# A change to a kernel

A Trainium2 kernel in raw Bass. Each change is traced through the code before it is run; then its result is given, and at the end why.

## The inputs

From the reference program:

~~~python
kernel_name = 'mk_sandwich_d1_jaxref_r4_b49a8e'
~~~

The reference program's inputs, by name, type and shape:

~~~text
L0_attn_input_tensor: float32 [8, 1024, 256]
L0_attn_Wx: float32 [512, 256]
L0_attn_Wz: float32 [512, 256]
L0_attn_conv_w: float32 [512, 1, 4]
L0_attn_conv_b: float32 [512]
L0_attn_Wb: float32 [512, 512]
L0_attn_Wc: float32 [512, 512]
L0_attn_Wdt: float32 [8, 512]
L0_attn_b_dt: float32 [8]
L0_attn_log_a: float32 [8]
L0_attn_d_param: float32 [8]
L0_attn_gn_w: float32 [512]
L0_attn_gn_b: float32 [512]
L0_attn_Wout: float32 [256, 512]
L0_ffn_w1: float32 [1024, 256]
L0_ffn_b1: float32 [1024]
L0_ffn_w2: float32 [256, 1024]
L0_ffn_b2: float32 [256]
~~~

## The kernel

This version passes the check below. Parts that the changes do not touch are left out, as marked.

~~~python
from contextlib import ExitStack
import concourse.bass as bass
from concourse import mybir
F32 = mybir.dt.float32
F16 = mybir.dt.float16
ALU = mybir.AluOpType
ACT = mybir.ActivationFunctionType
AX_X = mybir.AxisListType.X
AX_XY = mybir.AxisListType.XY
P = 128
NB, T, D = 8, 1024, 256
INNER, HEADS, HD, NS = 512, 8, 64, 64
TAPS = 4
FF = 1024
EPS = 1e-5
BLK = 512
NJ = T // BLK
NQ = BLK // P
KD = D // P
KI = INNER // P
HP = P // HD
# ... lines 22 to 24 left out
SW = 256.0
SX = 256.0
# ... lines 27 to 47 left out
def latest(*counts):
    return [c for c in counts if not any(d[0] is c[0] and d.rest > c.rest for d in counts)]
class Signal:
    def __init__(self, sem, each, step=1):
        self.sem, self.each, self.step = sem, each, step
    def count(self, t, n):
        return Count(self.sem, t.b, self.each * self.step, ((t.d + 1) * self.each + n) * self.step)
    def prime(self, eng):
        eng.sem_inc(self.sem, self.each * self.step)
class Ring:
# ... lines 58 to 61 left out
        for n, key in enumerate(keys):
# ... lines 63 to 68 left out
    def bank(self, key):
        return self.tensors[self.place[key][0]]
    def full_sem(self, key):
        return self.full_sems[self.place[key][0]]
    def full(self, t, key):
        k, m = self.place[key]
        if self.freed is not None:
            return Count(self.full_sems[k], 0, 0, self.once[k] + m + 1)
        return Count(self.full_sems[k], t.b, self.each[k], self.once[k] + (t.d + 1) * self.each[k] + m + 1)
    def empty(self, t, key):
        k, m = self.place[key]
        if m == 0 and self.freed is not None:
            return self.freed[k]
        of = self.last_use(k) if m == 0 else [x for x in self.keys if self.place[x] == (k, m - 1)][0]
        signal, n = self.read[of]
        if t is None:
            return signal, n
        return signal.count(t.ago(1) if m == 0 else t, n)
# ... lines 87 to 91 left out
def turn_steps(first, last):
    def own(*keys):
        return [("own", *k) for k in keys]
    def tail(*keys):
        return [("tail", *k) for k in keys]
    def weights(*keys):
        return [("own", "weights", *k) for k in keys] if first else []
    steps = []
    for j in range(NJ):
# ... lines 101 to 118 left out
        else:
            steps += own(("xi", 1, 0), ("xi", 1, 1), ("conv", 1, 0), ("head_stat", 0, 1))
            steps += own(("xi", 1, 2), ("conv", 1, 1), ("xi", 1, 3), ("z", 1, 0), ("z_in", 1, 0))
            steps += own(("silu", 1, 0), ("conv", 1, 2), ("z", 1, 1), ("z_in", 1, 1), ("silu", 1, 1), ("xs_hi", 1, 0), ("xs", 1, 0))
            steps += own(("conv", 1, 3), ("z", 1, 2), ("z_in", 1, 2), ("silu", 1, 2), ("xs_hi", 1, 1), ("xs", 1, 1))
            steps += own(("z", 1, 3), ("z_in", 1, 3), ("silu", 1, 3), ("xs_hi", 1, 2), ("xs", 1, 2), ("xs_hi", 1, 3), ("xs", 1, 3))
            steps += tail(("Wo", 1, 0), ("Wo", 1, 1)) + own(("load_u", 0))
        if j == 0:
            steps += weights(("Wdt", 0))
# ... lines 128 to 134 stand in the diff
            steps += weights(("Wc", 0), ("Wc", 1))
        steps += own(("B", j, 2)) + tail(("ff_norm", j))
        if j == 0:
            steps += weights(("Wc", 2), ("Wc", 3))
        steps += own(("B", j, 3))
        steps += tail(("gate", 1, 0), ("gate", 1, 1)) if j == 0 else []
        who, nj = ("next", 0) if j else ("own", 1)
        steps += own(("C", j, 0)) + tail(("uT", j)) + own(("cums", j), ("roles", j), ("skip", j), ("C", j, 1))
# ... lines 143 to 148 left out
        if j == 0:
            steps += weights(("w2", 2), ("w2", 3), ("alpha2", 0))
        steps += own(("sums", j)) + tail(("H", j, 2), ("H", j, 3))
        norm, xT = [(who, "in_norm", nj)], [(who, "xT", nj), (who, "load", nj)]
        steps += own(("decays", j), ("ends", j, 0), ("front", j, 0)) + tail(("H", j, 4), ("H", j, 5))
        if j == 0:
            steps += weights(("w1", 0), ("w1", 1))
# ... lines 156 to 162 stand in the diff
        steps += own(("carry", j, 2), ("back", j, 2))
        steps += tail(("gated", 1, 0)) if j == 0 else []
        steps += [(who, "conv", nj, 0, 0, 2)] if j else []
        steps += tail(("end_stat", j)) + own(("carry", j, 3)) + tail(("end_root", j), ("end_norm", j, 0), ("end_norm", j, 1))
        steps += [(who, "silu_table")] + own(("back", j, 3))
        steps += tail(("gated", 1, 1)) if j == 0 else []
# ... lines 169 to 173 left out
    steps = [("silu_table",), ("in_stat", 0), ("in_norm", 0), ("weights", "Wx", 0), ("weights", "Wx", 1)]
# ... lines 175 to 178 left out
    steps = [("load_u", NJ - 1), ("head_stat", NJ - 1, 1), ("gn_sum",), ("gn_mean",), ("gn_root",), ("gn_fold",)]
# ... lines 180 to 186 left out
def mamba_sandwich_kernel(nc, x, Wx, Wz, conv_w, conv_b, Wb, Wc, Wdt, b_dt, log_a, d_param, gn_w, gn_b,
                          Wout, w1, b1, w2, b2, out):
    ctx = ExitStack()
    with ctx:
        def sb(name, shape, dt=F32):
            return ctx.enter_context(nc.sbuf_tensor(name, shape, dt))
        def sem(name):
            return ctx.enter_context(nc.semaphore(name))
        ident = sb("ident", [P, P])
        upto = sb("upto", [P, P])
        after = sb("after", [P, P])
# ... lines 198 to 210 left out
        WxT = [sb(f"WxT{i}", [P, KD, INNER], F16) for i in range(2)]
        WzT = [sb(f"WzT{i}", [P, KD, INNER], F16) for i in range(2)]
# ... lines 213 to 228 left out
        gnb = vectors[:, (TAPS + 2) * KI:(TAPS + 3) * KI]
        b1_col = vectors[:, (TAPS + 3) * KI:(TAPS + 3) * KI + KF]
        last_tap = sb("last_tap", [P, KI])
        skip = sb("skip", [P, KI])
        bdt_row = sb("bdt_row", [P, HEADS])
        a_row = sb("a_row", [P, HEADS])
        table_in = sb("table_in", [P, 1])
# ... lines 236 to 245 stand in the diff
        CT = sb("CT", [P, KI, BLK])
        def small(name, dt=F32):
            return sb(name, [P, NQ, HEADS], dt)
        v_dt, abs_v, exp_v, one_e, e_back, e_rest, log_u = (small(n) for n in (
            "v_dt", "abs_v", "exp_v", "one_e", "e_back", "e_rest", "log_u"))
        dt_raw = small("dt_raw")
        dt_t = small("dt_t")
# ... lines 253 to 266 left out
        xdt = [sb(f"xdt{r}", [P, HEADS, HD]) for r in range(2)]
# ... lines 268 to 271 left out
        LNS = ("in", "mid", "ff", "end")
# ... lines 273 to 309 left out
        for who, kind, *key in opening_steps() + turn_steps(True, False):
            if kind == "weights" and key[0] not in ("rows", "alpha1", "ready"):
                turns.append(tuple(key))
        def uses(kind, *at):
# ... lines 314 to 320 stand in the diff
                return [("S", *at, g) for g in range(HP)]
            if kind == "carry":
                return [("St", *at), *[("Y", *at, p) for p in range(HP)]]
            if kind == "uP":
                return [("uP", *at, k) for k in range(KD)]
# ... lines 326 to 332 left out
        in_keys.sort(key=lambda key: (key[1], ("xi", "cums", "sums").index(key[0]), key))
# ... lines 334 to 339 left out
        for n, key in enumerate(turns):
# ... lines 341 to 356 left out
        def full(t, key):
            return ring_of(t, key).full(t, key)
        def empty(t, key):
            return ring_of(t, key).empty(t, key)
        def bank(t, key):
            return ring_of(t, key).bank(key)
        def full_sem(t, key):
            return ring_of(t, key).full_sem(key)
# ... lines 365 to 380 left out
        NCH = NJ * NQ
        x_in = [Signal(sem(f"x_in{j}"), 1, step=16) for j in range(NJ)]
        u_in = [Signal(sem(f"u_in{j}"), 1, step=16) for j in range(NJ)]
        stored = [Signal(sem(f"stored{j}"), 1, step=16) for j in range(NJ)]
        ln_stats = {w: Signal(sem(f"ln_stats_{w}"), NJ * NQ) for w in LNS}
        ln_moments = {w: Signal(sem(f"ln_moments_{w}"), NJ * NQ) for w in LNS}
        ln_eps = {w: Signal(sem(f"ln_eps_{w}"), NJ) for w in LNS}
        ln_rstd = {w: Signal(sem(f"ln_rstd_{w}"), NJ) for w in LNS}
        ln_shifts = {w: Signal(sem(f"ln_shifts_{w}"), NJ) for w in ln_shift}
# ... lines 390 to 395 stand in the diff
        first_hi = sem("first_hi")
        first_lo = sem("first_lo")
        halo = Signal(sem("halo"), NJ)
        xi_out = Signal(sem("xi_out"), NJ * KI)
        tap_out = Signal(sem("tap_out"), NJ * KI)
        conv_out = Signal(sem("conv_out"), NJ * KI * (TAPS - 1))
# ... lines 402 to 404 left out
        sh_hi = Signal(sem("sh_hi"), NJ * KI)
        sh_lo = Signal(sem("sh_lo"), NJ * KI)
        B_out = Signal(sem("B_out"), NJ * KI)
        C_out = Signal(sem("C_out"), NJ * KI)
# ... lines 409 to 419 left out
        seg_exp = Signal(sem("seg_exp"), NCH * HP)
        mt_out = Signal(sem("mt_out"), NCH * HP)
        xdt_out = Signal(sem("xdt_out"), NCH)
        xdw_out = Signal(sem("xdw_out"), NCH)
        bt_out = Signal(sem("bt_out"), NCH)
        E_out = Signal(sem("E_out"), NCH)
# ... lines 426 to 429 left out
        st_out = Signal(sem("st_out"), NCH)
        yT_out = Signal(sem("yT_out"), NCH * HP)
# ... lines 432 to 444 left out
        un_lo = Signal(sem("un_lo"), NJ)
        uh_hi = Signal(sem("uh_hi"), NJ, step=16)
        uh_lo = Signal(sem("uh_lo"), NJ, step=16)
# ... lines 448 to 455 left out
        def ffn_buffer(t, j):
            return xt[0] if isinstance(t.b, int) and (t.b + t.d, j) == (NB - 1, NJ - 1) else y2
        x_v = x.rearrange("b (j q p) d -> b j p q d", j=NJ, p=P)
        out_v = out.rearrange("b (j q p) d -> b j p q d", j=NJ, p=P)
# ... lines 460 to 465 stand in the diff
            return v.rearrange("p q (k d) -> p k q d", k=KD)
        def first_bank(k):
            return psum[2 + k]
        def after_last_input(t):
            return isinstance(t.b, int) and t.b + t.d == NB - 1
        def conv_sum(j, c):
            return ahead if j == c == 0 else xs[:, c, :]
        def ch(j, q):
            return j * NQ + q
# ... lines 475 to 483 left out
        def per_head(ap):
            return ap[:, :, None].to_broadcast([P, HEADS, HD])
        def heads(ap):
            return ap.rearrange("p (h n) -> p h n", h=HEADS)
        def before_block(t, j):
            return (t.ago(1), NJ - 1) if j == 0 else (t, j - 1)
        def two_before(t, n):
            m = (n - 2) % NCH
            return (t.ago(1) if n < 2 else t), m // NQ, m % NQ
# ... lines 493 to 504 left out
        for j in range(NJ):
            for k in range(KD):
                read[("uP", j, k)] = uh_lo, j + 1
            for c in range(KI):
                for name, signal in (("xi", tap_out), ("z", z_read), ("B", B_out), ("C", C_out)):
                    read[(name, j, c)] = signal, j * KI + c + 1
            read[("dt", j)] = dt_step, j * DT + 1
            read[("cums", j)] = cum_split, j + 1
# ... lines 513 to 519 stand in the diff
                    read[("seg", j, q, g)] = seg_exp, n * HP + g + 1
                    read[("S", j, q, g)] = mt_out, n * HP + g + 1
                    read[("Y", j, q, g)] = yT_out, n * HP + g + 1
            for f in range(KF):
                read[("H", j, f)] = hf_out, j * KF + f + 1
# ... lines 525 to 535 left out
        def all_batches(eng, handlers):
            run(opening_steps() + turn_steps(True, False), 0, handlers)
            for b in range(1, NB - 1):
                run(turn_steps(False, False), b, handlers)
            run(turn_steps(False, True), NB - 1, handlers)
            run(last_tail(), NB, handlers)
        block = ctx.enter_context(nc.Block())
        @block.sync
        def _(sp):
            def load(name, dst, src):
                sp.dma_start(dst, src).then_inc(arrived[name], 16)
            def load_turned(name, dst, src):
                load(name, dst[:, 0::2, :], src[:, 0::2, :])
                for g in range(HP):
                    load(name, dst[g * NS:(g + 1) * NS, 1::2, :], src[(1 - g) * NS:(2 - g) * NS, 1::2, :])
# ... lines 551 to 557 stand in the diff
            def load_x(t, j):
                if not opening(t):
                    sp.wait_ge(*xn_lo.count(t.ago(1), j + 1))
                sp.dma_start(xt[j][:, :, :], rows(x_v, t, j)).then_inc(x_in[j].sem, 16)
            def load_u(t, j):
                sp.wait_ge(*stored[j].count(t.ago(1), 1))
                sp.dma_start(u[j][:, :, :], rows(x_v, t, j)).then_inc(u_in[j].sem, 16)
            def store(t, j):
                sp.wait_ge(*o_out.count(t, (j + 1) * NQ))
                sp.dma_start(rows(out_v, t, j), u[j][:, :, :]).then_inc(stored[j].sem, 16)
# ... lines 568 to 591 left out
            def first_turn(t, k):
                if k == KD - 1:
                    sp.sem_inc(xh_hi.sem, xh_hi.step)
                    sp.sem_inc(xh_lo.sem, xh_lo.step)
            def turn_input(t, j):
                p, pj = before_block(t, j)
                sp.wait_ge(*full(p, ("z", pj, KI - 1)))
                sp.wait_ge(*xn_hi.count(t, (j + 1) * NQ))
                sp.dma_start_transpose(turned_out(xh[0]), turn[0][:, :, :, :].rearrange("p k q d -> p (k q d)")).then_inc(xh_hi.sem, 16)
                sp.wait_ge(*xn_lo.count(t, j + 1))
                sp.dma_start_transpose(turned_out(xh[1]), turn[1][:, :, :, :].rearrange("p k q d -> p (k q d)")).then_inc(xh_lo.sem, 16)
            def turn_middle(t, j):
                p, pj = before_block(t, j)
                sp.wait_ge(*full(p, ("H", pj, KF - 1)))
                sp.wait_ge(*un_hi.count(t, (j + 1) * NQ))
# ... lines 607 to 612 stand in the diff
            def load_middle(t, j):
                if t.number():
                    load_u(t, j)
            def weights(t, name, k):
                if name == "ready":
                    sp.wait_ge(act_set, ACT_SETUP)
# ... lines 619 to 625 stand in the diff
        @block.gpsimd
        def _(pool):
            for t, v in ((ident, 0.0), (upto, 1.0), (after, 1.0), (ones, 1.0), (head_mean, 0.0), (power, -0.5)):
                pool.memset(t[:, :], v).then_inc(masks_zero, 1)
            for v in past:
# ... lines 631 to 648 left out
            def inverse_root(w):
                def step(t, j):
                    pool.wait_ge(*ln_eps[w].count(t, j + 1))
# ... lines 652 to 676 left out
            def gate(t, j, m):
                n = 2 * j + m
                for c in range(KI if j else 0):
                    at = slice(n * BLK // 2, (n + 1) * BLK // 2)
                    pool.wait_ge(*yn_out.count(t, n * KI + c + 1))
                    pool.tensor_tensor(yT[:, c, at], yT[:, c, at], zs[:, c, at], ALU.mult).then_inc(g_late.sem, 1)
            def front(t, j, q):
# ... lines 684 to 692 left out
                s, sj, sq = two_before(t, n)
# ... lines 694 to 702 left out
            def carry(t, j, q):
# ... lines 704 to 711 left out
            def weights(t, name, k):
# ... lines 713 to 734 left out
        def _(act):
# ... lines 736 to 739 left out
            def weights(t, name, k):
# ... lines 741 to 768 left out
            def normal(w, out, v, t, j, i):
                act.wait_ge(*ln_shifts[w].count(t, j + 1))
                nc.scalar.activation(out[:, i, :], v[:, i, :], ACT.Identity, bias=ln_shift[w][:, i:i + 1],
                                     scale=rstd[w][:, i:i + 1]).then_inc(normed[w].sem, 1)
            def normal_high(w, signal, v, t, j, i):
                act.wait_ge(*ln_shifts[w].count(t, j + 1))
                nc.scalar.activation(turn[0][:, :, i, :], v[:, i, :].rearrange("p (k d) -> p k d", k=KD), ACT.Identity,
                                     bias=ln_shift[w][:, i:i + 1], scale=rstd[w][:, i:i + 1]).then_inc(signal.sem, 1)
            def input_norm(t, j):
# ... lines 778 to 780 left out
                act.wait_ge(*conv_out.count(s, (sj + 1) * KI * (TAPS - 1)))
                act.wait_ge(*uh_hi.count(*(t.ago(1), 1) if j else (t.ago(2), NJ)))
# ... lines 783 to 787 left out
            def ff_norm(t, j):
                if not after_last_input(t):
                    act.wait_ge(*conv_out.count(t.ago(-1), (j + 1) * KI * (TAPS - 1)))
                    act.wait_ge(*xh_hi.count(t.ago(-1), j + 1))
# ... lines 792 to 797 left out
                    normal("end", ffn_buffer(t, j), ffn_buffer(t, j), t, j, i)
            def first_turn(t, k):
                act.wait_ge(first_full, k + 1)
                nc.scalar.activation(xh[0][:, k, :], first_bank(k)[:, :], ACT.Copy).then_inc(first_hi, 1)
                if k == KD - 1:
# ... lines 803 to 809 stand in the diff
                s, sj = before_block(t, j)
# ... lines 811 to 816 stand in the diff
                    nc.scalar.activation(xi[:, :, 0:HALO], xi[:, :, BLK:BLK + HALO] if j else no_halo[:, :, :], ACT.Copy)\
                        .then_inc(halo.sem, 1)
                    act.wait_ge(*halo.count(t, j + 1))
                    if opening(t) and j == 0:
                        act.wait_ge(vectors_set, 2)
                act.wait_ge(*full(t, ("xi", j, c)))
                nc.scalar.activation(xi[:, c, HALO:HALO + BLK], bank(t, ("xi", j, c))[:, :], ACT.Copy,
                                     scale=1.0 / SW).then_inc(xi_out.sem, 1)
                if j == c == 0:
                    if not opening(t):
                        act.wait_ge(*full(t.ago(2), ("O", NJ - 1, NQ // 2 - 1)))
                elif c == (0 if j else 1):
                    past_readers(t, j)
                nc.scalar.activation(conv_sum(j, c), bank(t, ("xi", j, c))[:, :], ACT.Identity, bias=conv_bias[:, c:c + 1],
                                     scale=last_tap[:, c:c + 1]).then_inc(tap_out.sem, 1)
            def gate_in(t, j, c):
                if j == 0:
                    s, sj = before_block(t, j)
                    for need in latest(full(t, ("z", j, c)), full(s, ("S", sj, NQ - 1, HP - 1))):
                        act.wait_ge(*need)
                    nc.scalar.activation(BT[:, c, :], bank(t, ("z", j, c))[:, :], ACT.Copy, scale=1.0 / SW)\
                        .then_inc(z_read.sem, 1)
                else:
                    act.wait_ge(*full(t, ("z", j, c)))
                    act.wait_ge(*g_late.count(t.ago(1), 2 * KI))
                    nc.scalar.activation(zs[:, c, j * BLK:(j + 1) * BLK], bank(t, ("z", j, c))[:, :], ACT.Silu,
                                         scale=1.0 / SW).then_inc(z_read.sem, 1)
            def gate_silu(t):
                act.wait_ge(*z_read.count(t, KI))
                act.wait_ge(*g_out.count(t.ago(1), 2 * KI))
                for c in range(KI):
                    nc.scalar.activation(zs[:, c, 0:BLK], BT[:, c, :], ACT.Silu).then_inc(zs_out.sem, 1)
            def x_silu(t, j, c):
                act.wait_ge(*conv_out.count(t, (j * KI + c + 1) * (TAPS - 1)))
                if j == c == 0:
                    past_readers(t, j)
                nc.scalar.activation(xs[:, c, :], conv_sum(j, c), ACT.Silu).then_inc(xs_out.sem, 1)
            def x_high(t, j, c):
                act.wait_ge(*xs_out.count(t, j * KI + c + 1))
# ... lines 856 to 862 stand in the diff
            def step_log(t, j):
                act.wait_ge(*dt_step.count(t, j * DT + 3))
                nc.scalar.activation(log_u[:, :, :], one_e[:, :, :], ACT.Ln).then_inc(dt_act.sem, 1)
            def skip_term(t, j):
                act.wait_ge(*xs_out.count(t, (j + 1) * KI))
                if not opening(t):
                    act.wait_ge(*full(t.ago(1), ("Wo", j, NQ // 2 - 1)))
                for c in range(KI):
                    nc.scalar.activation(yT[:, c, j * BLK:(j + 1) * BLK], xs[:, c, :], ACT.Copy,
                                         scale=skip[:, c:c + 1]).then_inc(skip_out.sem, 1)
            def project_c(t, j, c):
                s, sj = before_block(t, j)
                for need in latest(full(t, ("C", j, c)), full(s, ("S", sj, NQ - 1, HP - 1))):
                    act.wait_ge(*need)
                if c == 0:
                    act.wait_ge(*Cd_out.count(s, (sj + 1) * NQ))
                nc.scalar.activation(CT[:, c, :], bank(t, ("C", j, c))[:, :], ACT.Copy, scale=1.0 / (SW * SX))\
                    .then_inc(C_out.sem, 1)
            def cum_top(t, j):
                s, sj = before_block(t, j)
                act.wait_ge(*full(t, ("cums", j)))
                act.wait_ge(*cum_split.count(s, sj + 1))
                nc.scalar.activation(cum_hi[:, :], bank(t, ("cums", j))[:, 0:P], ACT.Copy).then_inc(cum_high.sem, 1)
            def decay_exp(t, j):
                act.wait_ge(*full(t, ("sums", j)))
# ... lines 888 to 892 left out
            def front(t, j, q):
                n = ch(j, q)
                s, sj, sq = two_before(t, n)
# ... lines 896 to 899 left out
                                         bank(t, ("seg", j, q, g))[:, :], ACT.Exp).then_inc(seg_exp.sem, 1)
                act.wait_ge(*full(t, ("Bt", j, q)))
                nc.scalar.activation(bt[n % 2][:, :], bank(t, ("Bt", j, q))[:, :], ACT.Copy).then_inc(bt_out.sem, 1)
            def ends(t, j, q):
                n = ch(j, q)
                s, sj, sq = two_before(t, n)
                act.wait_ge(*full(t, ("E", j, q)))
                act.wait_ge(*YI_done.count(s, ch(sj, sq) + 1))
                nc.scalar.activation(Cd[n % 2][:, :, :].rearrange("p c t -> p (c t)"), bank(t, ("E", j, q))[:, :],
                                     ACT.Exp).then_inc(E_out.sem, 1)
            def head_normalise(t, j, m):
                act.wait_ge(*gn_step.count(t, 8))
                for c in range(KI):
                    n = 2 * j + m
                    v = yT[:, c, n * BLK // 2:(n + 1) * BLK // 2]
                    nc.scalar.activation(v, v, ACT.Identity, bias=gn_shift[:, c:c + 1],
                                         scale=gn_scale[:, c:c + 1]).then_inc(yn_out.sem, 1)
            def gated_high(t, j, m):
                s, sj = (t, 0) if ring_of(t, ("O", 0, 0)) is not final else (t.ago(1), NJ - 1)
                act.wait_ge(*full(s, ("O", sj, NQ // 2 - 1)))
                for c in range(2 * m, 2 * m + 2 if j else 0):
                    act.wait_ge(*g_late.count(t, KI + c + 1))
                    nc.scalar.activation(yg[j][0][:, c, :], yT[:, c, BLK:T], ACT.Copy, scale=SY).then_inc(yg_hi.sem, 1)
            def turned_high(t, j):
                s, sj = before_block(t, j)
                for k in range(KD):
                    for need in latest(full(t, ("uP", j, k)), full(s, ("H", sj, KF - 1))):
                        act.wait_ge(*need)
                    nc.scalar.activation(uh[0][:, k, :], bank(t, ("uP", j, k))[:, :], ACT.Copy).then_inc(uh_hi.sem, uh_hi.step // KD)
            def hidden(t, j, f):
                act.wait_ge(*full(t, ("H", j, f)))
                act.wait_ge(*hh_lo.count(t, j * KF + f - 1))
                nc.scalar.activation(hf[f % 2][:, :], bank(t, ("H", j, f))[:, :], ACT.Gelu,
                                     bias=b1_col[:, f:f + 1], scale=alpha1[:, f:f + 1]).then_inc(hf_out.sem, 1)
            all_batches(act, {
                "weights": weights, "silu_table": table(ACT.Silu), "gelu_table": table(ACT.Gelu), "in_norm": input_norm, "ff_norm": ff_norm, "end_norm": end_norm, "first_turn": first_turn, "xi": project_x,
                "z_in": gate_in, "z_silu": gate_silu, "silu": x_silu, "xs_hi": x_high, "dt": step_exp,
                "log": step_log, "cums": cum_top, "skip": skip_term, "C": project_c, "decays": decay_exp, "front": front, "ends": ends,
# ... lines 938 to 944 stand in the diff
            def statistics(w, t, j, tile, ready, eps=EPS):
                for i in range(NQ):
                    ready(i)
                    nc.vector.bn_stats(stats[w][:, i, :], tile(i)).then_inc(ln_stats[w].sem, 1)
                dve.wait_ge(*ln_stats[w].count(t, (j + 1) * NQ))
                dve.sem_inc(stats_seen, 1)
                for i in range(NQ):
                    nc.vector.bn_aggr(moments[w][:, i, :], stats[w][:, i, :]).then_inc(ln_moments[w].sem, 1)
                dve.wait_ge(*ln_moments[w].count(t, (j + 1) * NQ))
# ... lines 954 to 957 left out
                nc.vector.tensor_scalar(var_eps[w][:, :], moments[w][:, :, 1], eps, None, ALU.add)\
                    .then_inc(ln_eps[w].sem, 1)
# ... lines 960 to 970 left out
            def first_turn(t, k):
                dve.wait_ge(first_hi, k + 1)
                nc.vector.tensor_tensor(xh[1][:, k, :], first_bank(k)[:, :], xh[0][:, k, :], ALU.subtract).then_inc(first_lo, 1)
                if k == KD - 1:
                    dve.sem_inc(xn_lo.sem, 1)
            def input_low(t, j):
                dve.wait_ge(*uh_lo.count(*(t.ago(1), 1) if j else (t.ago(2), NJ)))
                dve.wait_ge(*xn_made.count(t, (j + 1) * NQ))
                dve.wait_ge(*xn_hi.count(t, (j + 1) * NQ))
                nc.vector.tensor_tensor(turn[1][:, :, :, :], by_feature(xt[j][:, :, :]), turn[0][:, :, :, :], ALU.subtract)\
                    .then_inc(xn_lo.sem, 1)
            def convolve(t, j, c, first=0, end=TAPS - 1):
# ... lines 983 to 985 left out
                for k in range(first, end):
                    if k:
                        dve.wait_ge(*conv_out.count(t, (j * KI + c) * (TAPS - 1) + k))
                    nc.vector.scalar_tensor_tensor(out=conv_sum(j, c), in0=xi[:, c, k:k + BLK], scalar=taps[:, c, k:k + 1],
# ... lines 990 to 996 stand in the diff
                if opening(t) and j == 0:
                    dve.wait_ge(arrived["rows"], 16 * ROWS)
                parts = bank(t, ("dt", j))[:, 0:2 * NQ * HEADS].rearrange("p (q i h) -> p i q h", q=NQ, i=2)
                nc.vector.scalar_tensor_tensor(out=v_dt[:, :, :], in0=parts[:, 1], scalar=1.0 / (SW * SX),
                                               in1=bdt_row[:, None, :].to_broadcast([P, NQ, HEADS]), op0=ALU.mult,
                                               op1=ALU.add).then_inc(dt_low.sem, 1)
                dve.wait_ge(*dt_low.count(t, j + 1))
                nc.vector.scalar_tensor_tensor(out=v_dt[:, :, :], in0=parts[:, 0], scalar=1.0 / (SW * SX), in1=v_dt[:, :, :],
                                               op0=ALU.mult, op1=ALU.add).then_inc(dt_step.sem, 1)
                dve.wait_ge(*dt_step.count(t, j * DT + 1))
                nc.vector.scalar_tensor_tensor(out=abs_v[:, :, :], in0=v_dt[:, :, :], scalar=-1.0, in1=v_dt[:, :, :],
                                               op0=ALU.mult, op1=ALU.max).then_inc(dt_step.sem, 1)
            def step_mid(t, j):
                s = j * DT
                dve.wait_ge(*dt_act.count(t, j * 2 + 1))
                nc.vector.tensor_scalar(one_e[:, :, :], exp_v[:, :, :], 1.0, None, ALU.add).then_inc(dt_step.sem, 1)
# ... lines 1013 to 1017 left out
            def step_out(t, j):
                s = j * DT
                dve.wait_ge(*dt_act.count(t, j * 2 + 2))
                nc.vector.scalar_tensor_tensor(out=dt_raw[:, :, :], in0=v_dt[:, :, :], scalar=0.0, in1=log_u[:, :, :],
                                               op0=ALU.max, op1=ALU.add).then_inc(dt_step.sem, 1)
                dve.wait_ge(*dt_step.count(t, s + 6))
                nc.vector.tensor_tensor(dt_t[:, :, :], dt_raw[:, :, :], e_rest[:, :, :], ALU.add).then_inc(dt_step.sem, 1)
# ... lines 1025 to 1038 left out
            def project_b(t, j, c):
# ... lines 1040 to 1044 left out
                nc.vector.tensor_scalar(BT[:, c, :], bank(t, ("B", j, c))[:, :], 1.0 / (SW * SX), None, ALU.mult)\
                    .then_inc(B_out.sem, 1)
# ... lines 1047 to 1054 left out
            def roles(t, j):
# ... lines 1056 to 1061 left out
                for need in latest(full(s, ("seg", sj, NQ - 1, HP - 1)), full(s, ("E", sj, NQ - 1))):
                    dve.wait_ge(*need)
                dve.wait_ge(*cum_roles.count(t, (j + 1) * 2))
                for g in range(HP):
                    rows = rows_of(g)
                    nc.vector.tensor_tensor(of_target[g][rows, :, :], cum_target[rows, None, :].to_broadcast([HALF, KI, P]),
                                            pair_mask[rows, :, :], ALU.mult).then_inc(ends_made.sem, 1)
                for g in range(HP):
                    rows = rows_of(g)
                    nc.vector.tensor_tensor(of_source[g][rows, :, :, :],
                                            cum_source[rows, None, None, :].to_broadcast([HALF, NQ, 2, P]),
                                            chunk_mask[rows, :, None, :].to_broadcast([HALF, NQ, 2, P]), ALU.mult)\
                        .then_inc(ends_made.sem, 1)
            def front(t, j, q):
# ... lines 1076 to 1086 stand in the diff
                    dve.wait_ge(*full(t, ("S", j, q, g)))
                    dve.wait_ge(*seg_exp.count(t, n * HP + g + 1))
                    v = mt[n % 2][:, g].rearrange("p c t -> p (c t)")
                    nc.vector.tensor_tensor(v, bank(t, ("S", j, q, g))[:, :], v, ALU.mult).then_inc(mt_out.sem, 1)
            def carry(t, j, q):
                n = ch(j, q)
                dve.wait_ge(*full(t, ("St", j, q)))
                dve.wait_ge(*st_scaled.count(t, n + 1))
                nc.vector.tensor_tensor(state[:, :, :], state[:, :, :],
                                        bank(t, ("St", j, q))[:, 0:KI * HD].rearrange("p (c n) -> p c n", c=KI),
                                        ALU.add).then_inc(st_out.sem, 1)
            def back(t, j, q):
                n = ch(j, q)
                dve.wait_ge(*skip_out.count(t, (j + 1) * KI))
                for p in range(HP):
                    dve.wait_ge(*full(t, ("Y", j, q, p)))
                    v = yT[:, p::2, n * P:(n + 1) * P]
                    nc.vector.tensor_tensor(v, bank(t, ("Y", j, q, p))[:, 0:KI // HP * P].rearrange("p (c t) -> p c t", t=P),
                                            v, ALU.add).then_inc(yT_out.sem, 1)
# ... lines 1106 to 1138 left out
            def gate(t, j, m):
                for c in range(0 if j else KI):
                    at = slice(m * BLK // 2, (m + 1) * BLK // 2)
# ... lines 1142 to 1200 left out
            def weights(t, name, k):
# ... lines 1202 to 1267 left out
        def _(pe):
# ... lines 1269 to 1274 left out
            def cols(k):
                return slice(k * P, (k + 1) * P)
            def weights(t, name, k):
# ... lines 1278 to 1288 left out
                if name == "alpha2":
                    pe.wait_ge(wide_set, KD)
                    for m in range(KD):
                        mm = nc.tensor.matmul(w[:, cols(m)], alpha2_wide[m], ident[:, :], start=True, stop=True)
                    mm.then_inc(turned, 1)
                    return
                pe.wait_ge(arrived[name], 16 * {"vectors": VECTORS, "w1": NJ, "w2": KD, "Wb": 1 + HP, "Wc": 1 + HP}.get(name, 1))
# ... lines 1296 to 1298 left out
                elif name in ("Wx", "Wz", "Wb", "Wc"):
                    src = {"Wx": Wx_in, "Wz": Wz_in, "Wb": Wb_in, "Wc": Wc_in}[name]
# ... lines 1301 to 1309 left out
                at = 0
                for part in parts:
                    rows = part.shape[0]
                    mm = nc.tensor.transpose(w[:, at:at + rows], part, ident[0:rows, 0:rows])
                    at += rows
                mm.then_inc(turned, 1)
            YI_done.prime(pe)
            def split_product(t, key, w, v, n, m, ready=None):
                pe.wait_ge(*empty(t, key))
                terms = [(k, i, h) for k in range(n) for i, h in ((0, 0), (1, 0), (0, 1))]
# ... lines 1320 to 1326 stand in the diff
                for i in range(NQ):
                    if k == 0:
                        pe.wait_ge(*xn_made.count(t, i + 1))
                    mm = nc.tensor.transpose(first_bank(k)[:, cols(i)], xt[0][:, i, cols(k)], ident[:, :])
                mm.then_inc(first_full, 1)
            def project_x(t, j, c):
                if c == 0 and not (opening(t) and j == 0):
                    pe.wait_ge(*xh_hi.count(t, j + 1))
                    pe.wait_ge(*xh_lo.count(t, j + 1))
# ... lines 1336 to 1347 stand in the diff
                    pe.wait_ge(*setup_read["Wdt", 0])
                for need in latest(empty(t, key), sh_lo.count(t, (j + 1) * KI)):
                    pe.wait_ge(*need)
# ... lines 1351 to 1357 stand in the diff
                if opening(t) and j == c == 0:
                    pe.wait_ge(*setup_read["Wb", KI - 1])
                first = (lambda k: sh_lo.count(t, j * KI + k + 1)) if c == 0 else None
                split_product(t, ("B", j, c), WbT, sh, KI, c, first)
# ... lines 1362 to 1365 left out
            def running_sums(t, j):
                key = ("cums", j)
                pe.wait_ge(*dt_step.count(t, (j + 1) * DT))
                pe.wait_ge(*empty(t, key))
                nc.tensor.matmul(bank(t, key)[:, 0:P], da_wide[:, :, :, :].rearrange("p g a n -> p (g a n)"), upto[:, :],
                                 start=True, stop=True).then_inc(full_sem(t, key), 1)
            def decay_sums(t, j):
                key = ("sums", j)
                pe.wait_ge(*empty(t, key))
                nc.tensor.matmul(bank(t, key)[:, 0:NQ * HEADS], after[:, :], da[:, :], start=True, stop=True)
                for g in range(HP):
                    mm = nc.tensor.matmul(bank(t, key)[g * HD:(g + 1) * HD, NQ * HEADS:NQ * (HEADS + KI)], ones[:, 0:HD],
                                          of_side(da[:, :], g), start=True, stop=True)
                mm.then_inc(full_sem(t, key), 1)
            def front(t, j, q):
# ... lines 1381 to 1383 left out
                for g in range(HP):
                    key = ("seg", j, q, g)
                    pe.wait_ge(*empty(t, key))
                    for a in range(2):
                        part = slice(a * HALF, (a + 1) * HALF)
# ... lines 1389 to 1401 stand in the diff
                    pe.wait_ge(*ends_made.count(t, j * 2 * HP + HP))
                pe.wait_ge(*empty(t, key))
                for g in range(HP):
                    rows = rows_of(g)
                    mm = nc.tensor.matmul(bank(t, key)[rows, :], end_mask[rows, q, :],
                                          of_target[g][rows, :, :].rearrange("p c t -> p (c t)"), start=True, stop=True)
                mm.then_inc(full_sem(t, key), 1)
            def score(t, j, q):
                for g in range(HP):
                    pe.wait_ge(*empty(t, ("S", j, q, g)))
                for c in range(KI):
                    for g in range(HP):
                        key = ("S", j, q, g)
                        rows = slice(g * NS, (g + 1) * NS)
                        mm = nc.tensor.matmul(bank(t, key)[:, cols(c)], BT[rows, c, cols(q)], CT[rows, c, cols(q)],
                                              start=True, stop=True)
                        if c == KI - 1:
                            mm.then_inc(full_sem(t, key), 1)
            def carry(t, j, q):
# ... lines 1421 to 1423 left out
                for need in latest(empty(t, st), bt_out.count(t, n + 1), xdw_out.count(t, n + 1)):
                    pe.wait_ge(*need)
                for h in range(HEADS):
                    c, rows = h // HP, half(h)
                    mm = nc.tensor.matmul(bank(t, st)[rows, c * HD:(c + 1) * HD],
# ... lines 1429 to 1434 left out
                for h in range(HEADS):
                    c, g, rows = h // HP, h % HP, half(h)
                    mm = nc.tensor.matmul(bank(t, y[c % 2])[g * HD:(g + 1) * HD, cols(c // 2)], state[rows, c, :],
                                          Cd[r][rows, c, :], start=(c < 2), stop=False)
                mm.then_inc(YI_done.sem, 1)
            def back(t, j, q):
# ... lines 1441 to 1443 left out
                for p in range(HP):
                    key = ("Y", j, q, p)
                    for c in range(p, KI, 2):
                        for g in range(HP):
                            mm = nc.tensor.matmul(bank(t, key)[g * HD:(g + 1) * HD, cols(c // 2)], xdt[r][:, c * HP + g, :],
# ... lines 1449 to 1456 left out
            def attention_out(t, j, m):
# ... lines 1458 to 1460 left out
                for i in (2 * m, 2 * m + 1) if j else ():
                    terms = [(c, w, v) for c in range(KI) for w, v in ((0, 0), (1, 0), (0, 1))]
                    for a, (c, w, v) in enumerate(terms):
                        mm = nc.tensor.matmul(bank(t, key)[:, (i % 2) * D:(i % 2 + 1) * D], yg[j][v][:, c, cols(i)],
                                              WoutT_parts[w][:, c, :], start=(a == 0), stop=(a == len(terms) - 1))
                for i in () if j else (2 * m, 2 * m + 1):
                    for c in range(KI):
                        mm = nc.tensor.matmul(bank(t, key)[:, (i % 2) * D:(i % 2 + 1) * D],
# ... lines 1469 to 1471 left out
            def turn_middle(t, j):
                for k in range(KD):
                    key = ("uP", j, k)
                    pe.wait_ge(*empty(t, key))
                    for i in range(NQ):
                        if k == 0:
                            pe.wait_ge(*un_out.count(t, j * NQ + i + 1))
                        mm = nc.tensor.transpose(bank(t, key)[:, cols(i)], un[:, i, cols(k)], ident[:, :])
                    mm.then_inc(full_sem(t, key), 1)
            def hidden(t, j, f):
# ... lines 1482 to 1487 left out
                for a, (k, i) in enumerate(terms):
                    mm = nc.tensor.matmul(bank(t, key)[:, :], sign1T[:, k, cols(f)], uh[i][:, k, :],
                                          start=(a == 0), stop=(a == len(terms) - 1))
                mm.then_inc(full_sem(t, key), 1)
            def ffn_out(t, j, m):
                key = ("O", j, m)
                pe.wait_ge(*empty(t, key))
                for i in (2 * m, 2 * m + 1):
                    terms = [(f, p) for f in range(KF) for p in range(2)]
                    for a, (f, p) in enumerate(terms):
                        if i == p == 0:
                            pe.wait_ge(*hh_lo.count(t, j * KF + f + 1))
                        mm = nc.tensor.matmul(bank(t, key)[:, (i % 2) * D:(i % 2 + 1) * D], hh[p][:, f, cols(i)],
# ... lines 1501 to 1524 left out
~~~

## The check

Each version is built for the chip and then run in the instruction-level simulator with its race detector on. The run must end, and the outputs must be finite and agree with the reference within bounds. A version can fail by a data race, a semaphore race, a deadlock, NaN or inf, wrong values, a read of memory that it has not written, or a refusal by the build. The simulator fills memory that was never written with NaN and refuses most reads of bytes that still belong to an earlier tile. The race detector takes semaphore waits and drains, with what follows from them, as order. Queue order serves between TensorE's matmuls and transposes, except in the row-tile case below; on another engine it does not order a compute instruction's write after an earlier compute instruction's read, whatever the distance. It also counts as data races, when nothing orders them, two engines on one PSUM bank and 32-partition quadrant, reads included; two matmuls from different row tiles of one tiling mode into one bank and quadrant; and two Pool instructions in which different Q7 cores both read or both write the same 16 partitions, the cores being counted from each operand's start partition. A wait on an engine's compute instruction covers its earlier compute instructions. Most reads of SBUF or PSUM bytes last written under another tensor's name are refused, padding included.

## Change 1, to the kernel above

~~~diff
--- before.py
+++ after.py
@@ -128,7 +128,7 @@
         steps += tail(("mid_stat", j)) + own(("B", j, 0), ("dt", j))
         if j == 0:
             steps += weights(("rows", 0))
-        steps += own(("log", j))
+        steps += own(("X", j, 0), ("X", j, 1), ("log", j))
         steps += tail(("mid_norm", j)) + own(("B", j, 1), ("decay", j)) + tail(("gelu_table",))
         steps += tail(*[("fold", 1, m) for m in range(2 if j == 0 else 0)], ("ff_stat", j))
         if j == 0:
@@ -156,7 +156,7 @@
         steps += own(("score", j, 0), ("ends", j, 1), ("front", j, 1)) + tail(("H", j, 6), ("H", j, 7))
         if j == 0:
             steps += weights(("w1", 2), ("w1", 3), ("alpha1", 0))
-        steps += own(("score", j, 1), ("carry", j, 0)) + norm + tail(("O", j, 0)) + own(("back", j, 0)) + xT
+        steps += own(("X", j, 2), ("score", j, 1), ("X", j, 3), ("carry", j, 0)) + norm + tail(("O", j, 0)) + own(("back", j, 0)) + xT
         steps += own(("ends", j, 2), ("front", j, 2), ("score", j, 2), ("carry", j, 1)) + tail(("O", j, 1)) + own(("back", j, 1))
         steps += own(("ends", j, 3), ("front", j, 3), ("score", j, 3))
         steps += [(who, "xi", nj, 0)] + own(("head_stat", 1, 0)) if j else []
@@ -236,10 +236,12 @@
         xt = [sb(f"xt{j}", [P, NQ, D]) for j in range(NJ)]
         xh = [sb(f"xh{i}", [P, KD, BLK], F16) for i in range(2)]
         xi = sb("xi", [P, KI, XI_ROW])
+        x_turned = [xi[:, KI - 1 if r else 0, 0:BLK].bitcast(F16).rearrange("p (i c f) -> p i c f", i=2, c=KI) for r in range(2)]
         turn = [xi[:, 1 + i, 0:BLK].bitcast(F16).rearrange("p (k q d) -> p k q d", k=KD, q=NQ) for i in range(2)]
         no_halo = sb("no_halo", [P, KI, HALO])
         xs = sb("xs", [P, KI, BLK])
-        sh = [sb(f"sh{i}", [P, KI, BLK], F16) for i in range(2)]
+        sh_rows = [sb(f"sh{i}", [P, NQ, KI, P], F16) for i in range(2)]
+        sh = [v[:, :, :, :].rearrange("p q c t -> p c q t") for v in sh_rows]
         zs = sb("zs", [P, KI, T])
         yT = sb("yT", [P, KI, T])
         BT = sb("BT", [P, KI, BLK])
@@ -314,7 +316,7 @@
             if kind in ("xi", "z", "B", "C", "dt", "cums", "sums", "Wo", "H", "O"):
                 return [(kind, *at)]
             if kind == "front":
-                return [*[("seg", *at, g) for g in range(HP)], ("X", *at), ("Bt", *at)]
+                return [*[("seg", *at, g) for g in range(HP)], None, ("Bt", *at)]
             if kind == "ends":
                 return [("E", *at)]
             if kind == "score":
@@ -390,6 +392,8 @@
         xn_made = Signal(sem("xn_made"), NJ * NQ)
         xn_hi = Signal(sem("xn_hi"), NJ * NQ)
         xn_lo = Signal(sem("xn_lo"), NJ)
+        x_rows = [Signal(sem(f"x_rows{r}"), NCH // 2, step=32) for r in range(2)]
+        x_sum = Signal(sem("x_sum"), NCH)
         xh_hi = Signal(sem("xh_hi"), NJ, step=16)
         xh_lo = Signal(sem("xh_lo"), NJ, step=16)
         first_full = sem("first_full")
@@ -460,6 +464,9 @@
         VECTORS, ROWS = 5, 3 + HP
         MASKS_ZERO, MASKS_MADE = 10, HP + 6
         DVE_SETUP, ACT_SETUP = 3 + NJ, KI // 2 + 2 * KD + KF // 2
+        def by_chunk(v):
+            return v.rearrange("p (q t) -> p q t", t=P)
+        xh_moving = [v[:, :, :].rearrange("p k (q t) -> p k q t", t=P) for v in xh]
         def turned_out(dst):
             return dst[:, :, :].rearrange("p k (q t) -> p (k q) t", t=P)
         def by_feature(v):
@@ -513,7 +520,7 @@
             read[("sums", j)] = decays_out, j + 1
             for q in range(NQ):
                 n = ch(j, q)
-                for name, signal in (("X", xdt_out), ("Bt", bt_out), ("E", E_out)):
+                for name, signal in (("Bt", bt_out), ("E", E_out)):
                     read[(name, j, q)] = signal, n + 1
                 read[("St", j, q)] = st_out, n + 1
                 for g in range(HP):
@@ -551,7 +558,7 @@
             for j in range(NJ):
                 for signal in (x_in[j], u_in[j], stored[j]):
                     signal.prime(sp)
-            for signal in (xh_hi, xh_lo, uh_hi, uh_lo):
+            for signal in (xh_hi, xh_lo, uh_hi, uh_lo, *x_rows):
                 signal.prime(sp)
             def rows(view, t, j):
                 return view[bass.ds(t.number(), 1), j].rearrange("a p q d -> p (a q) d")
@@ -607,6 +614,17 @@
                 sp.dma_start_transpose(turned_out(uh[0]), turn[0][:, :, :, :].rearrange("p k q d -> p (k q d)")).then_inc(uh_hi.sem, 16)
                 sp.wait_ge(*un_lo.count(t, j + 1))
                 sp.dma_start_transpose(turned_out(uh[1]), turn[1][:, :, :, :].rearrange("p k q d -> p (k q d)")).then_inc(uh_lo.sem, 16)
+            def turn_tokens(t, j, q):
+                n = ch(j, q)
+                r = q % 2
+                s, sj, sq = two_before(t, n)
+                if q == 0:
+                    sp.wait_ge(*conv_out.count(t, (j + 1) * KI * (TAPS - 1)))
+                    sp.wait_ge(*sh_hi.count(t, (j + 1) * KI))
+                    sp.wait_ge(*sh_lo.count(t, (j + 1) * KI))
+                sp.wait_ge(*x_sum.count(s, ch(sj, sq) + 1))
+                for i in range(2):
+                    sp.dma_start_transpose(x_turned[r][:, i, :, :], sh_rows[i][:, q, :, :].rearrange("p c t -> p (c t)")).then_inc(x_rows[r].sem, 16)
             def load_next(t, j):
                 if t.number() + 1 < NB:
                     load_x(t.ago(-1), j)
@@ -619,7 +637,7 @@
                     sp.wait_ge(dve_set, DVE_SETUP)
                     for j in range(NJ):
                         load_u(Batch(0), j)
-            all_batches(sp, {"first_turn": first_turn, "weights": weights, "xT": turn_input, "uT": turn_middle,
+            all_batches(sp, {"first_turn": first_turn, "weights": weights, "xT": turn_input, "uT": turn_middle, "X": turn_tokens,
                              "load": load_next, "load_u": load_middle, "end_add": store})
             for j in range(NJ):
                 sp.wait_ge(*stored[j].count(Batch(NB - 1), 1))
@@ -803,7 +821,6 @@
                     act.sem_inc(xn_hi.sem, NQ)
             def past_readers(t, j):
                 s, sj = before_block(t, j)
-                act.wait_ge(*full(s, ("X", sj, NQ - 1)))
                 act.wait_ge(*sh_lo.count(s, (sj + 1) * KI))
                 act.wait_ge(*skip_out.count(s, (sj + 1) * KI))
             def project_x(t, j, c):
@@ -811,6 +828,7 @@
                 if c == 0:
                     act.wait_ge(*conv_out.count(s, (sj + 1) * KI * (TAPS - 1)))
                     act.wait_ge(*xi_out.count(s, (sj + 1) * KI))
+                    act.wait_ge(*x_sum.count(s, (sj + 1) * NQ))
                     if not (opening(t) and j == 0):
                         act.wait_ge(*xh_hi.count(t, j + 1))
                         act.wait_ge(*xh_lo.count(t, j + 1))
@@ -856,7 +874,9 @@
                 if c == 0:
                     s, sj = before_block(t, j)
                     act.wait_ge(*full(s, ("C", sj, KI - 1)))
-                nc.scalar.activation(sh[0][:, c, :], xs[:, c, :], ACT.Copy, scale=SX).then_inc(sh_hi.sem, 1)
+                    for landed in x_rows:
+                        act.wait_ge(*landed.count(s, (sj + 1) * NQ // 2))
+                nc.scalar.activation(sh[0][:, c], by_chunk(xs[:, c, :]), ACT.Copy, scale=SX).then_inc(sh_hi.sem, 1)
             def step_exp(t, j):
                 act.wait_ge(*dt_step.count(t, j * DT + 2))
                 nc.scalar.activation(exp_v[:, :, :], abs_v[:, :, :], ACT.Exp, scale=-1.0).then_inc(dt_act.sem, 1)
@@ -938,7 +958,7 @@
                 "fold": head_normalise, "gated": gated_high, "uP": turned_high, "H": hidden})
         @block.vector
         def _(dve):
-            for s in (*ln_stats.values(), *ln_moments.values(), *ln_eps.values(), xn_lo, un_lo, conv_out, sh_lo, B_out,
+            for s in (*ln_stats.values(), *ln_moments.values(), *ln_eps.values(), x_sum, xn_lo, un_lo, conv_out, sh_lo, B_out,
                       dt_low, dt_step, da_seen, cum_split, cum_roles, ends_made, mt_out, xdt_out, st_out, yT_out, gn_st, gn_mo, gn_step, g_out,
                       yg_lo, mid_out, hh_hi, hh_lo, y2_scaled):
                 s.prime(dve)
@@ -990,7 +1010,11 @@
                                                    in1=conv_sum(j, c), op0=ALU.mult, op1=ALU.add).then_inc(conv_out.sem, 1)
             def x_low(t, j, c):
                 dve.wait_ge(*sh_hi.count(t, j * KI + c + 1))
-                nc.vector.scalar_tensor_tensor(out=sh[1][:, c, :], in0=xs[:, c, :], scalar=SX, in1=sh[0][:, c, :],
+                if c == 0:
+                    s, sj = before_block(t, j)
+                    for landed in x_rows:
+                        dve.wait_ge(*landed.count(s, (sj + 1) * NQ // 2))
+                nc.vector.scalar_tensor_tensor(out=sh[1][:, c], in0=by_chunk(xs[:, c, :]), scalar=SX, in1=sh[0][:, c],
                                                op0=ALU.mult, op1=ALU.subtract).then_inc(sh_lo.sem, 1)
             def step_in(t, j):
                 dve.wait_ge(*full(t, ("dt", j)))
@@ -1076,11 +1100,14 @@
                 n = ch(j, q)
                 r = n % 2
                 s, sj, sq = two_before(t, n)
-                for need in latest(full(t, ("X", j, q)), full(s, ("Y", sj, sq, HP - 1))):
-                    dve.wait_ge(*need)
+                dve.wait_ge(*full(s, ("Y", sj, sq, HP - 1)))
                 dve.wait_ge(*xdw_out.count(s, ch(sj, sq) + 1))
-                nc.vector.tensor_tensor(xdt[r][:, :, :], heads(bank(t, ("X", j, q))[:, :]), per_head(dt_t[:, q, :]),
-                                        ALU.mult).then_inc(xdt_out.sem, 1)
+                dve.wait_ge(*x_rows[q % 2].count(t, n // 2 + 1))
+                hi, lo = [x_turned[q % 2][:, i, :, :].rearrange("p c f -> p (c f)") for i in range(2)]
+                nc.vector.tensor_tensor(xdt[r][:, :, :], heads(hi), heads(lo), ALU.add).then_inc(x_sum.sem, 1)
+                dve.wait_ge(*x_sum.count(t, n + 1))
+                nc.vector.scalar_tensor_tensor(out=xdt[r][:, :, :], in0=xdt[r][:, :, :], scalar=1.0 / SX, in1=per_head(dt_t[:, q, :]),
+                                               op0=ALU.mult, op1=ALU.mult).then_inc(xdt_out.sem, 1)
             def score(t, j, q):
                 n = ch(j, q)
                 for g in range(HP):
@@ -1320,7 +1347,7 @@
                 for a, (k, i, h) in enumerate(terms):
                     if ready and i == h == 0:
                         pe.wait_ge(*ready(k))
-                    mm = nc.tensor.matmul(bank(t, key)[:, :], w[i][:, k, cols(m)], v[h][:, k, :], start=(a == 0),
+                    mm = nc.tensor.matmul(by_chunk(bank(t, key)[:, :]), w[i][:, k, cols(m)], v[h][:, k], start=(a == 0),
                                           stop=(a == len(terms) - 1))
                 mm.then_inc(full_sem(t, key), 1)
             def first_turn(t, k):
@@ -1336,12 +1363,12 @@
                 if opening(t) and j == c == 0:
                     pe.wait_ge(first_lo, KD)
                     pe.wait_ge(low_set, KD)
-                split_product(t, ("xi", j, c), WxT, xh, KD, c)
+                split_product(t, ("xi", j, c), WxT, xh_moving, KD, c)
             def project_z(t, j, c):
                 if opening(t) and j == c == 0:
                     pe.wait_ge(*setup_read["Wz", KD - 1])
                     pe.wait_ge(vectors_set, 1)
-                split_product(t, ("z", j, c), WzT, xh, KD, c)
+                split_product(t, ("z", j, c), WzT, xh_moving, KD, c)
             def step_size(t, j):
                 key = ("dt", j)
                 if opening(t) and j == 0:
@@ -1351,7 +1378,7 @@
                 for q in range(NQ):
                     for k in range(KI):
                         for h, width in ((0, 2 * HEADS), (1, HEADS)):
-                            mm = nc.tensor.matmul(bank(t, key)[:, 2 * q * HEADS:2 * q * HEADS + width], sh[h][:, k, cols(q)],
+                            mm = nc.tensor.matmul(bank(t, key)[:, 2 * q * HEADS:2 * q * HEADS + width], sh[h][:, k, q, :],
                                                   WdtT_wide[:, k, 0:width], start=(k == h == 0), stop=(k == KI - 1 and h == 1))
                 mm.then_inc(full_sem(t, key), 1)
             def project_b(t, j, c):
@@ -1389,13 +1416,12 @@
                         mm = nc.tensor.matmul(bank(t, key)[:, :].rearrange("p (c t) -> p c t", c=KI)[:, :, part],
                                               of_source[g][:, q, a, :], of_target[g][:, :, part], start=True, stop=True)
                     mm.then_inc(full_sem(t, key), 1)
-                for name, src in (("X", xs), ("Bt", BT)):
-                    key = (name, j, q)
-                    for need in latest(empty(t, key), B_out.count(t, (j + 1) * KI), C_out.count(t, (j + 1) * KI)):
-                        pe.wait_ge(*need)
-                    for c in range(KI):
-                        mm = nc.tensor.transpose(bank(t, key)[:, cols(c)], src[:, c, cols(q)], ident[:, :])
-                    mm.then_inc(full_sem(t, key), 1)
+                key = ("Bt", j, q)
+                for need in latest(empty(t, key), B_out.count(t, (j + 1) * KI), C_out.count(t, (j + 1) * KI)):
+                    pe.wait_ge(*need)
+                for c in range(KI):
+                    mm = nc.tensor.transpose(bank(t, key)[:, cols(c)], BT[:, c, cols(q)], ident[:, :])
+                mm.then_inc(full_sem(t, key), 1)
             def ends(t, j, q):
                 key = ("E", j, q)
                 if q == 0:
~~~

### Trace

1. Hunks in order.
- Steps: `("X", j, 0), ("X", j, 1)` go before `log`; `("X", j, 2)` and `("X", j, 3)` go around `score 1`.
- `x_turned[r]`: F16 views of `xi` rows 0 and 3. `sh` becomes a permuted view of `sh_rows` [P, NQ, KI, P].
- `uses("front")`: the `X` key becomes `None`.
- New semaphores `x_rows[0..1]` (each 4, step 32) and `x_sum` (each 8).
- `by_chunk` and `xh_moving` views; `read["X"]` removed.
- SP: `x_rows` primed, `turn_tokens` added and registered as "X".
- ACT: `past_readers` drops `full X`; `project_x` gains `x_sum`; `x_high` gains `x_rows`.
- DVE: `x_sum` primed; `x_low` gains `x_rows`; `front` builds `xdt` from two F16 halves in two instructions.
- PE: `split_product`, `step_size` and callers use the new views; the X transposes go.

2. Shapes. `xi[:, row, 0:512]` is 2048 B, or 1024 F16 elements = 2 × 4 × 128. Each transpose input is `sh_rows[i][:, q]` as [128, 512], with output [128, 4, 128]. By the same convention as `turned_out`, where column block (k q) of the source lands in block (k q) with tokens along the row, out[t, c, f] = in[f, c·128 + t]. So `p (c f)` gives feature c·128+f of token t, which is what the old bank held at `cols(c)`. `heads` splits 512 into 8 × 64. The layout is right.

3. Arithmetic. hi = fp16(256x) and lo = fp16(256x − hi). Their sum in fp32 is 256x to about 22 bits; times 1/256, times `dt_t`. This matches x·dt well within what the projections using the same split tolerate.

4. Are the DMA transposes legal? Two-byte dtype, SP queue, SBUF destination, 128 partitions. The Trainium skill on DMA asks for 32-byte alignment. Sources lie at q·1024 B. Row 0's destination halves are 0 and 1024 B from the base of `xi`. Row 3 starts at 3·XI_ROW·4 bytes, and XI_ROW is in lines left out; `turn` already puts transpose sources at XI_ROW·4 and 2·XI_ROW·4. This point cannot be settled from the printed lines. All transposes stay on SP, so no second transposing stream arises.

5. Semaphore counts for `x_rows`. Prime is 4·32 = 128. Chunk n=0, r=0: DVE waits `count(t, 1)` = (4+1)·32 = 160 in batch 0, reached by two DMAs of 16. n=2: 192; n=4: 224; n=6: 256, the batch's last. For r=1: n=1 gives 160 and n=7 gives 256. Could a later pair fill in for an unfinished one? A pair for n+2 is issued only after `x_sum` of n, and that add comes after DVE saw the full value for n. Only one pair per semaphore is ever unaccounted, and its full total is awaited.

6. `x_sum`: prime 8. SP in batch 0, n=0 waits (t−1, chunk 6) = 7, met by the prime. n=2 waits 8+1 = 9, which is front 0. n=7 waits 8+6 = 14. ACT's opening wait is 8; for j=1 it is 8+4 = 12, after the fourth add. Correct.

7. `xi` rows under the transposed data. Does SP overwrite `xi` while convolution reads it? At q=0 it waits `conv_out` at (j+1)·12; those taps follow `xi_out`, so the ACT writes are covered too. q=1 follows the same waits on SP. Is the halo lost between j=0 and j=1? It is read from `BLK:BLK+HALO`, while the view ends at BLK. Does the next block write `xi` too early? `project_x` at c==0 waits `x_sum.count(s, (sj+1)*NQ)` before the halo copy, and rows 1 to 3 follow on ACT. `turn` occupies rows 1 and 2, disjoint from 0 and 3.

8. `sh` reuse. SP's transposes start after all four `sh_hi` and `sh_lo`. The next `x_high` waits both `x_rows` at (sj+1)·2 and `full C`, which covers PE's dt, B and C reads. `x_low` waits both `x_rows` also. Those values cannot be reached by the new block's DMAs, since these need the new `sh_hi`.

9. Removed waits. `past_readers` guarded `xs` against PE's transposes; the remaining readers are `x_high` (ACT, followed by `x_low` through `sh_hi`), `x_low` and `skip`, covered by `sh_lo` and `skip_out`. In DVE `front`, `full X` also implied PE's `cums`, hence `dt_step` complete, hence `dt_t` written. Is `dt_t` now read unordered? The second instruction comes after `dve.wait_ge(*x_sum.count(t, n + 1))`, and the add it names is issued after the `dt_t` write on DVE, so that wait covers it.

10. `xdt[r]` is overwritten after `full Y` and `xdw_out` of chunk n−2, the PE and Pool readers. The in-place second step is behind the `x_sum` wait. PE's consumption is after `xdw_out`/`xdt_out` waits, partly in lines left out; `carry` shows `xdw_out.count(t, n + 1)` and precedes `back`.

11. Deadlock. SP order within block j: X0, X1, uT, X2, X3, xT. X0 needs conv, `sh_hi`, `sh_lo`, and `x_sum` of the prior block, all earlier in the list. X2 needs front 0 and X3 needs front 1; both stand before them. DVE front 2 needs X2, listed earlier. The next `xi 0` on ACT needs front 3's add, also listed earlier, and front 3 needs Y of chunk 1, from `back 1`. No cycle shows.

12. Matmul views. `sh[h][:, k]` is [P, 4, 128] with steps 512 and 1; output `by_chunk(bank)` is [P, 4, 128] inside one bank. `xh_moving` has the same shape. `sh[h][:, k, q, :]` is [P, 128], contiguous. ACT's `sh[0][:, c]` and its input agree, as do the three operands of `x_low`. Partition steps remain dim 0 only.

13. PSUM rotation. `None` keeps a slot where X stood. Whether `Ring` and the key builder skip `None` is in lines 58 to 68 and 326 to 356, left out. No printed line looks up `read[None]` except by way of a placed key, so no fault is established. "X" as a step kind matches none of the printed branches of `uses`. `Bt` keeps its `empty`, `B_out` and `C_out` waits.

14. Space is unchanged: `sh_rows` is 4096 B each, as before, and `x_turned` is an alias. Three semaphores are added; the total is not printed.

15. Weighing: nothing in the printed lines fails. The riskiest new access is the transpose into `xi` rows 0 and 3, closed on one side by SP's `conv_out` wait and on the other by ACT's `x_sum` wait. Left over are the row 3 alignment and the handling of `None`. The forecast is that the version passes.

Verdict before the run: it passes the check (chance of passing: 77 in 100).

### Result

The version passed the check.

## Why change 1 passed

A near version failed with a semaphore race:

~~~text
SemaphoreRace: DVE (I-5708) waits for semaphore $161 xr_hi >= 144, which can be met by SP (I-98) (incremented it to 144) and also by SP (I-101) (incremented it to 160): on hardware the wait may pass after either.
~~~

From that version to this one (the hunks that bear on the fault; 3 others are left out):

~~~diff
--- before.py
+++ after.py
@@ -393,6 +393,5 @@
         xn_hi = Signal(sem("xn_hi"), NJ * NQ)
         xn_lo = Signal(sem("xn_lo"), NJ)
-        xr_hi = Signal(sem("xr_hi"), NCH, step=16)
-        xr_lo = Signal(sem("xr_lo"), NCH, step=16)
+        x_rows = [Signal(sem(f"x_rows{r}"), NCH // 2, step=32) for r in range(2)]
         x_sum = Signal(sem("x_sum"), NCH)
         xh_hi = Signal(sem("xh_hi"), NJ, step=16)
@@ -625,6 +624,6 @@
                     sp.wait_ge(*sh_lo.count(t, (j + 1) * KI))
                 sp.wait_ge(*x_sum.count(s, ch(sj, sq) + 1))
-                for i, landed in enumerate((xr_hi, xr_lo)):
-                    sp.dma_start_transpose(x_turned[r][:, i, :, :], sh_rows[i][:, q, :, :].rearrange("p c t -> p (c t)")).then_inc(landed.sem, 16)
+                for i in range(2):
+                    sp.dma_start_transpose(x_turned[r][:, i, :, :], sh_rows[i][:, q, :, :].rearrange("p c t -> p (c t)")).then_inc(x_rows[r].sem, 16)
             def load_next(t, j):
                 if t.number() + 1 < NB:
@@ -1102,6 +1103,5 @@
                 dve.wait_ge(*full(s, ("Y", sj, sq, HP - 1)))
                 dve.wait_ge(*xdw_out.count(s, ch(sj, sq) + 1))
-                dve.wait_ge(*xr_hi.count(t, n + 1))
-                dve.wait_ge(*xr_lo.count(t, n + 1))
+                dve.wait_ge(*x_rows[q % 2].count(t, n // 2 + 1))
                 hi, lo = [x_turned[q % 2][:, i, :, :].rearrange("p c f -> p (c f)") for i in range(2)]
                 nc.vector.tensor_tensor(xdt[r][:, :, :], heads(hi), heads(lo), ALU.add).then_inc(x_sum.sem, 1)
~~~

The change could most easily have broken where two chunks' transposes are in flight together. `("X", j, 0), ("X", j, 1)` are adjacent, and SP's `x_sum` wait looks two chunks back, so chunk 1 does not wait for chunk 0.

In the near version all chunks shared `xr_hi`: prime 8·16 = 128, chunk 0 brings it to 144 and chunk 1 to 160. DVE's `xr_hi.count(t, n + 1)` for n = 0 is 144. The message names exactly this wait and SP's two increments, I-98 and I-101. The Trainium skill, on DMA completion, gives the hardware reason: a DMA's engines post their increments separately, so a second DMA on the same semaphore can fill the count before the first has landed.

The passing version has `x_rows[r]`, one semaphore per buffer. Chunk 0 takes `x_rows[0]` from 128 to 160 with its two DMAs, and DVE waits for 160, their full sum. Chunk 1 counts on `x_rows[1]`. The next user of `x_rows[0]`, chunk 2, is held by `sp.wait_ge(*x_sum.count(s, ch(sj, sq) + 1))` at 9. Front 0's add makes that increment, and it is issued after DVE's wait for 160. The rule comes from the message and the skill alike.

The trace in hindsight. The forecast was right. Step 5 decided it: it asked whether a later pair could fill in for an unfinished one, and closed this with the `x_sum` wait. Its values 160, 192, 224, 256 and step 6's 7, 9, 14, 8, 12 recount correctly. Steps 4 and 13 left open the row 3 alignment, which depends on `XI_ROW`, and the handling of `None` in the rings; step 10 rested partly on left-out lines. The pass settles that the build accepts both and that the simulator's values agree. What the chip does at that alignment is not run.

To carry over. When a change adds DMAs that fill alternating buffers, check that each buffer waited for separately while another is in flight has its own semaphore, or that the other's DMAs are issued only after the increments that the wait counts; with its own semaphore, check that the wait takes the full sum of all DMAs sharing it, and that the next DMA on it is issued only after that wait has passed or after the increments that the wait counts.
